# A change to a kernel

A Trainium2 kernel in raw Bass. Each change is traced through the code before it is run; then its result is given, and at the end why.

## The inputs

From the reference program:

~~~python
kernel_name = 'mk_audio_tower_d2_tok_audfeat768_r4_a84fa1'
~~~

The reference program's inputs, by name, type and shape:

~~~text
x: float32 [16, 256, 192]
L0_tok_w: float32 [192, 1]
L0_tok_b: float32 [1]
L0_attn_Wq: float32 [192, 192]
L0_attn_bq: float32 [192]
L0_attn_Wk: float32 [192, 192]
L0_attn_bk: float32 [192]
L0_attn_Wv: float32 [192, 192]
L0_attn_bv: float32 [192]
L0_attn_Wo: float32 [192, 192]
L0_attn_bo: float32 [192]
L0_attn_ws: float32 [16]
L0_attn_bs: float32 [1]
L0_ffn_W1: float32 [768, 192]
L0_ffn_b1: float32 [768]
L0_ffn_W2: float32 [192, 768]
L0_ffn_b2: float32 [192]
L0_ffn_s_gelu: float32 []
L0_ffn_s_out: float32 []
L1_attn_Wq: float32 [192, 192]
L1_attn_bq: float32 [192]
L1_attn_Wk: float32 [192, 192]
L1_attn_bk: float32 [192]
L1_attn_Wv: float32 [192, 192]
L1_attn_bv: float32 [192]
L1_attn_Wo: float32 [192, 192]
L1_attn_bo: float32 [192]
L1_ffn_W1: float32 [16, 192, 192]
L1_ffn_b1: float32 [16, 192]
L1_ffn_W2: float32 [16, 192, 192]
L1_ffn_b2: float32 [16, 192]
L1_ffn_Wg: float32 [16, 192]
L1_ffn_bg: float32 [16]
~~~

## The kernel

This version passes the check below. Parts that the changes do not touch are left out, as marked.

~~~python
from contextlib import ExitStack
import concourse.bass as bass
from concourse import mybir
F32 = mybir.dt.float32
BF16 = mybir.dt.bfloat16
I32 = mybir.dt.int32
U32 = mybir.dt.uint32
U8 = mybir.dt.uint8
ALU = mybir.AluOpType
ACT = mybir.ActivationFunctionType
AX = mybir.AxisListType
RMAX = bass.bass_isa.ReduceOp.max
B, N, D = 16, 256, 192
KEEP = int(round(N * 0.7))
TA = 128
TB = KEEP - TA
TILES = ((0, TA), (1, TB))
HEADS, HD = 12, 16
DA, DB = 128, D - 128
SLOTS = B + 2
ROWS = 2 * SLOTS
# ... lines 22 to 30 left out
WIDE = 256
EPS = 1e-5
HID = 4 * D
HT = HID // 128
# ... lines 35 to 44 left out
XS_ROWS = EXPERTS * CAP + (XT - CAP // 128) * 128
RW = 2 * D + 2
RING, TILE_RING, OUT_RING = 4, 12, 4
MAGIC = 1.5 * 2.0 ** 23
def build(nc, I, out):
    ctx = ExitStack()
    with ctx:
        def sb(name, shape, dt=F32):
            return ctx.enter_context(nc.sbuf_tensor(name, shape, dt))
        def sem(name):
            return ctx.enter_context(nc.semaphore(name))
# ... lines 56 to 68 stand in the diff
            size = 1
            for n in shape[1:]:
                size *= n
            a = shared[0:shape[0], carved[0]:carved[0] + size]
            carved[0] += size
            if len(shape) == 2:
                return a
            names = "abc"[:len(shape) - 1]
# ... lines 77 to 84 stand in the diff
        bs_col = sb("bs_col", [128, 1])
        head_of = sb("head_of", [128, 8])
        ws_place = sb("ws_place", [128, 4, 32])
# ... lines 88 to 97 stand in the diff
        diff = sb("diff", [128, ROWS])
        var = sb("var", [128, ROWS])
        std = sb("std", [128, ROWS])
        rstd = sb("rstd", [128, ROWS])
        newt = sb("newt", [128, ROWS])
        norm_wide = sb("norm_wide", [128, 2, WIDE])
        normed = norm_wide[:, :, 0:D]
        xT_wide = sb("xT_wide", [128, 2, WIDE])
# ... lines 106 to 110 left out
        bs_neg = sb("bs_neg", [128, 1])
        p_sb = [sb(f"p_sb{n}", [128, KEEP + WIDE]) for n in range(2)]
# ... lines 113 to 117 left out
        w1_store, w2_store = sb("w1_store", [128, 4 * RW]), sb("w2_store", [128, HT * D])
        w1q = w1_store[:, 0:2 * HID].rearrange("p (r h) -> p r h", r=2)
        w2f = w2_store[:, :].rearrange("p (c d) -> p c d", c=HT)
        w2q = sb("w2q", [128, HT, D], BF16)
# ... lines 122 to 129 left out
        w_inv = sb("w_inv", [128, 2])
# ... lines 131 to 134 left out
        fnorm = [norm_wide, sb("fnorm1", [128, 2, WIDE])]
        gelu = [pt_region[:, n * HW:(n + 1) * HW] for n in range(2)]
        HQ = HT * WIDE // 2
        hq = [pt_region[:, 2 * HW + n * HQ:2 * HW + (n + 1) * HQ].bitcast(BF16).rearrange("p (c t) -> p c t", c=HT)
              for n in range(2)]
        y_sb = shared[:, 3584:3584 + 2 * D]
        psum = ctx.enter_context(nc.psum_tensor("psum", [128, 8 * 512], F32))
# ... lines 142 to 147 stand in the diff
        xn3 = work[:, 0:2 * B * D].rearrange("p (k d) -> p k d", d=D)
        PT1 = ROUNDS * SLOTS1 * KEEP
        ctx1 = pt_region[:, 2 * PT1:2 * PT1 + ROUNDS * WIDE].rearrange("p (r t) -> p r t", t=WIDE)
        pt1 = [pt_region[:, n * PT1:(n + 1) * PT1].rearrange("p (r j t) -> p r j t", r=ROUNDS, j=SLOTS1) for n in range(2)]
        BLOCK = EXPERTS * D
        ew1, ew2 = (work[:, 2 * n * BLOCK:2 * (n + 1) * BLOCK].rearrange("p (r c) -> p r c", r=2) for n in range(2))
        FREE1 = 2 * PT1 + ROUNDS * WIDE
        stage = [part.rearrange("p (t c) -> p t c", t=2) for part in
# ... lines 156 to 219 left out
        xq = [sb(f"xq{n}", [128, 2, WIDE], BF16) for n in range(2)]
        xqT = [sb(f"xqT{n}", [128, 2, WIDE], BF16) for n in range(2)]
        carved[0] = 0
        q1 = [carve([128, ROUNDS, TP]) for n in range(2)]
        k1 = [carve([128, ROUNDS, TP]) for n in range(2)]
        v1 = [carve([128, HEADS, 32]) for n in range(2)]
        v1_tail = sb("v1_tail", [128, 2, HEADS, 32])
        peaks = sb("peaks", [128, ROUNDS, 256])
# ... lines 228 to 235 stand in the diff
        const_step = sem("const_step")
        ws_ready = sem("ws_ready")
# ... lines 238 to 249 stand in the diff
        resid_ready = sem("resid_ready")
        filled = sem("filled")
        stats_done = sem("stats_done")
# ... lines 253 to 255 left out
        normed_ready = sem("normed_ready")
# ... lines 257 to 285 left out
        w_scaled = sem("w_scaled")
        wq_step = sem("wq_step")
# ... lines 288 to 388 left out
        def staged(eng, step, lags, count=B, body=2):
            ahead, behind = lags
            first = -(-max(4, behind) // body) * body
            last = (count - ahead) // body * body
            for i in range(first):
                step(i, i % body)
            with eng.Fori(first // body, last // body) as j:
                for par in range(body):
                    step(body * j + par, par)
            for i in range(last, count + behind):
                step(i, i % body)
        def real(b, count=B):
            return not isinstance(b, int) or 0 <= b < count
        def need(eng, sem, value):
            if not isinstance(value, int) or value > 0:
                eng.wait_ge(sem, value)
        def load_tile(eng, i):
            row = eng.value_load(owner_i[i:i + 1, 1:2], min_val=0, max_val=XS_ROWS - 128)
            need(eng, ey_ready, i - TILE_RING + 1)
            eng.dma_start(xs[i % TILE_RING], xs_dram[bass.ds(row, 128), :]).then_inc(xs_loaded[i % TILE_RING], 16)
# ... lines 409 to 416 stand in the diff
            sp.dma_start(b1_col[:, :], I["L0_ffn_b1_cols"]).then_inc(wf_loaded, 16)
# ... lines 418 to 430 stand in the diff
                    sp.dma_start(wsrc[n][1][DB * h:DB * h + DB, :], I[f"L1_attn_W{name}"][DA:D, :]).then_inc(w1_loaded, 16)
            sp.dma_start(bv1[:, :], I["L1_attn_bv"].partition_broadcast(128)).then_inc(w1_loaded, 16)
            sp.wait_ge(w1_step, 2)
            sp.dma_start(wo1[:, 0, :], I["L1_attn_Wo"][0:DA, :]).then_inc(w1_loaded, 16)
            sp.dma_start(wo1[0:DB, 1, :], I["L1_attn_Wo"][DA:D, :]).then_inc(w1_loaded, 16)
            sp.dma_start(wo1[DB:DB + 1, 1, :], I["L1_attn_bo"].rearrange("(o d) -> o d", o=1)).then_inc(w1_loaded, 16)
            for j in range(4):
                for n, name in enumerate("qk"):
                    sp.dma_start(bqk1[n][32 * j:32 * j + HD, :],
                                 I[f"L1_attn_b{name}_cols"][HD * j:HD * j + HD, :]).then_inc(w1_loaded, 16)
            sp.wait_ge(w1_step, 2)
            sp.dma_start(wg[:, 0, :], I["L1_ffn_WgT"][0:DA, :]).then_inc(wg_loaded, 16)
            sp.dma_start(wg[0:DB, 1, :], I["L1_ffn_WgT"][DA:D, :]).then_inc(wg_loaded, 16)
            sp.dma_start(wg[DB:DB + 1, 1, :], I["L1_ffn_bg"].rearrange("(o d) -> o d", o=1)).then_inc(wg_loaded, 16)
            sp.wait_ge(pad_ready, 2)
            for lo in range(0, XS_ROWS, 2048):
                n = min(2048, XS_ROWS - lo) // 128
                sp.dma_start(xs_dram[lo:lo + 128 * n, :].rearrange("(j p) d -> p j d", p=128),
                             pad_row[:, :].unsqueeze(1).to_broadcast([128, n, RW])).then_inc(e_zeroed, 16)
            def load_expert(dst, loaded, r, wt, bias):
                lo, hi = ((0, DA), (DA, D))[r]
                sp.dma_start(dst[0:hi - lo, r, :].rearrange("p (e h) -> p e h", h=D),
                             I[wt][:, lo:hi, :].rearrange("e p h -> p e h")).then_inc(loaded, 16)
                if r:
                    sp.dma_start(dst[DB:DB + 1, 1, :], I[bias].rearrange("(o e) d -> o (e d)", o=1)).then_inc(loaded, 16)
            sp.wait_ge(resid_added, 2 * B)
            load_expert(ew2, ew2_loaded, 0, "L1_ffn_W2T", "L1_ffn_b2")
            sp.wait_ge(ew_blank, 1)
            load_expert(ew2, ew2_loaded, 1, "L1_ffn_W2T", "L1_ffn_b2")
            sp.wait_ge(xq_ready, B // 2)
            load_expert(ew1, ew1_loaded, 0, "L1_ffn_W1T", "L1_ffn_b1")
            sp.wait_ge(ew_blank, 2)
            load_expert(ew1, ew1_loaded, 1, "L1_ffn_W1T", "L1_ffn_b1")
            sp.wait_ge(tiles_ready, 1)
            for n in range(RING):
                sp.wait_ge(sent[n], 32 * B // RING)
            for i in range(0, XT, 2):
                load_tile(sp, i)
        @block.gpsimd
        def _(pool):
            step = [0]
            def chain(ins):
                step[0] += 1
                ins.then_inc(const_step, 1)
                pool.wait_ge(const_step, step[0])
# ... lines 476 to 491 stand in the diff
            pool.wait_ge(resid_blank, 2)
# ... lines 493 to 496 left out
            pool.tensor_copy(ident16[:, :], ident[:, :])
# ... lines 498 to 517 left out
            pool.iota(tok_idx[:, :], pattern=[[KEEP, B], [128, 2]], base=0, channel_multiplier=1).then_inc(e_consts, 1)
            pool.wait_ge(e_consts, 1)
            pool.affine_select(out=wrest[:, 0:128], in_=wrest[:, 0:128], compare_op=ALU.is_gt, fill=0.0,
                               base=0, pattern=[[1, 128]], channel_multiplier=-1).then_inc(e_consts, 1)
# ... lines 522 to 524 left out
            for n, value in enumerate((0.5, 1.0 / D, 0.25, EPS, -0.5, 1597463007.0, 1.5)):
                ins = pool.memset(tnum[:, n, :], value)
# ... lines 527 to 543 stand in the diff
                    k = 2 * (c + 1) + t
                    ins = pool.tensor_scalar(normed[0:rows, t, :], resid[0:rows, c + 1, t, :],
                                             mean[0:rows, k:k + 1], rstd[0:rows, k:k + 1], ALU.subtract, ALU.mult)
                ins.then_inc(normed_ready, 1)
            def pool_sums(b, g):
# ... lines 549 to 551 left out
                    pool.wait_ge(k_ready, b + 1)
                need(pool, scored, n - 3)
# ... lines 554 to 560 stand in the diff
                    if g == 1 and b + 1 < B:
                        pre_norm(b + 1)
# ... lines 563 to 569 left out
            for n in range(3):
# ... lines 571 to 580 left out
                for m in range(3):
                    rows = slice(DB, 128) if m == 1 else slice(0, DB)
                    chain1(pool.tensor_copy(by_head[3 if m < 2 else 4][rows], src[rows]))
                    chain1(pool.tensor_copy(taken, src))
                    if m < 2:
                        chain1(pool.tensor_tensor(rest, src, taken, ALU.subtract))
                        src = rest
            pool.sem_inc(w1_ready, 1)
            pool.wait_ge(args_pool, B * GROUPS)
            pool.wait_ge(resid_added, 2 * B)
            pool.memset(xn3[:, 1::2, :], 0.0).then_inc(qv_blank, 1)
            pool.memset(ctx1[:, :, :], 0.0)
            pool.memset(ew2[:, 1, :], 0.0).then_inc(ew_blank, 1)
            for n in range(2):
                pool.memset(eh[n][:, :], 0.0)
            for n in range(2):
                pool.memset(q1[n][:, :, :], 0.0)
# ... lines 598 to 606 left out
            def pair_norms(j, phase, rows=2):
                at = [0]
                cols = slice(0, 2 * rows)
# ... lines 610 to 647 left out
            def stage_index(c):
                if c >= RING:
                    pool.wait_ge(sent[c % RING], 32 * (c // RING))
                pool.tensor_copy(stage[c % RING][:, :, D + 1].bitcast(I32), tok_idx[:, 2 * c:2 * c + 2]).then_inc(idx_ready, 1)
            def send_rows(c):
# ... lines 653 to 656 left out
                for t, rows in TILES:
                    pool.indirect_dma_start(xs_dram[:, :],
                                            bass.IndirectOffsetOnAxis(ap=slot_i[0:rows, 2 * c + t:2 * c + t + 1], axis=0),
                                            stage[c % RING][0:rows, t, :], None).then_inc(sent[c % RING], 16)
# ... lines 661 to 679 left out
            for i in range(XT):
                pool.wait_ge(ey_ready, i + 1)
                pool.indirect_dma_start(rows_out, bass.IndirectOffsetOnAxis(ap=idx_col[:, i:i + 1], axis=0),
                                        ey[i % OUT_RING][:, :], None, bounds_check=B * KEEP - 1,
                                        oob_is_err=False).then_inc(y_sent[i % OUT_RING], 16)
            for n in range(OUT_RING):
                pool.wait_ge(y_sent[n], 16 * len(range(n, XT, OUT_RING)))
# ... lines 687 to 694 stand in the diff
            w = w0_loaded
            act.wait_ge(w0_blank, 1)
            for dst, wt, bias in ((wq0, "L0_attn_WqT", "L0_attn_bq"), (wk0, "L0_attn_WkT", "L0_attn_bk")):
                for r, (lo, hi) in enumerate(((0, DA), (DA, D))):
                    act.dma_start(dst[0:hi - lo, r, 0:D], I[wt][lo:hi, :]).then_inc(w, 16)
                    act.dma_start(dst[0:hi - lo, r, D:WIDE], I[wt][lo:hi, DA:D]).then_inc(w, 16)
                row = I[bias].rearrange("(o d) -> o d", o=1)
                act.dma_start(dst[DB:DB + 1, 1, 0:D], row).then_inc(w, 16)
                act.dma_start(dst[DB:DB + 1, 1, D:WIDE], row[:, DA:D]).then_inc(w, 16)
            for dst, wt, bias in ((wv0, "L0_attn_WvT", "L0_attn_bv"), (wo0, "L0_attn_WoT", "L0_attn_bo")):
                act.dma_start(dst[:, 0, :], I[wt][0:DA, :]).then_inc(w, 16)
                act.dma_start(dst[0:DB, 1, :], I[wt][DA:D, :]).then_inc(w, 16)
                act.dma_start(dst[DB:DB + 1, 1, :], I[bias].rearrange("(o d) -> o d", o=1)).then_inc(w, 16)
            act.preload_act_table_set("exp_and_others")
# ... lines 709 to 721 stand in the diff
            def exps(b, k):
                p, w = b * DUOS + k, duo(k)
                if k == 0:
                    need(act, ctx_psum, 2 * b - 2)
                act.wait_ge(turned, p + 1)
                act.activation(pt[b % 2][:, :, 256 * k:256 * k + 128 * w],
                               bank_pt[p % 2].rearrange("p (s c) -> p s c", s=2)[:, :, 0:128 * w],
                               ACT.Exp, bias=bs_neg[:, :], scale=1.0).then_inc(exp_done, 1)
# ... lines 730 to 744 left out
            def ffn_step(i, par):
                if real(i + 1):
# ... lines 747 to 749 left out
                    act.activation(fx[1 - par][:, :, :], bank_pre.rearrange("p (r t) -> p r t", r=2)[:, :, 0:KEEP],
                                   ACT.Copy).then_inc(f_xT_ready, 1)
                if real(i):
# ... lines 753 to 762 left out
                    act.activation(gelu[par].bitcast(I32), gelu[par], ACT.Copy, scale=inv_gelu[:, :]).then_inc(gelu_done, 1)
# ... lines 764 to 766 left out
            def xqT_out(c):
# ... lines 768 to 770 left out
                act.activation(xqT[c % 2][:, :, TP:WIDE], turned[:, :, TA:TP], ACT.Copy).then_inc(xqT_ready, 1)
            def qk_move(c, fill):
                bank = bank_out if fill else bank_pre
                act.wait_ge(qkv_psum, 4 * c + fill + 1)
                for col in range(2):
                    kind, r = ((0, col), (1, col), (col, 2))[fill]
                    dst, scale, bias = ((q1, x_pow, bq_pow), (k1, x_scale, bqk1[1]))[kind]
# ... lines 778 to 780 left out
            def scale_round(b, r):
# ... lines 782 to 784 left out
                act.activation(pt1[b % 2][:, r, :, :].rearrange("p (k s) t -> p k s t", s=2).bitcast(I32),
                               score_slots[(r + 1) % 2], ACT.Copy).then_inc(scaled1, 1)
# ... lines 787 to 793 left out
            def ctx1T_move(b):
                act.wait_ge(ctx1T_psum, b + 1)
                act.activation(ctxT_wide[:, :, 0:TP], bank_pre.rearrange("p (r t) -> p r t", r=2)[:, :, 0:TP],
                               ACT.Copy).then_inc(ctx1T_ready, 1)
            def stage_resid(c):
# ... lines 799 to 803 left out
                act.activation(stage[c % RING][:, :, D + 2:RW], resid[:, c + 1, :, :], ACT.Copy).then_inc(staged_in, 1)
            def gxT_move(b):
                act.wait_ge(gxT_psum, b + 1)
                act.activation(gate_xT[b][:, :, 0:TP], turn_banks[b].rearrange("p (r t) -> p r t", r=2)[:, :, 0:TP],
                               ACT.Copy).then_inc(gxT_ready, 1)
# ... lines 809 to 855 left out
            for i in range(XT + 1):
                if real(i, XT):
                    act.wait_ge(exT_psum, i + 1)
                    need(act, eh_psum, i - 1)
                    act.activation(exT[i % 2][:, :], bank_k[i % 2][:, 0:WIDE], ACT.Copy).then_inc(exT_ready, 1)
# ... lines 861 to 867 left out
        def _(dve):
# ... lines 869 to 873 left out
            for part in (ws_place[:, :, :], norm_wide[:, :, :], fnorm[1][:, :, :], xT_wide[:, :, :], ctx_wide[:, :, :], ctxT_wide[:, :, :],
                         p_sb[0][:, :], p_sb[1][:, :], v_sb[0][:, 1, :, :], v_sb[1][:, 1, :, :], v1_tail[:, :, :, :]):
# ... lines 876 to 881 left out
                dve.memset(v_sb[n][0:TB, 1, :, HD:VC], 1.0)
# ... lines 883 to 905 stand in the diff
                wlink[0] += 1
# ... lines 907 to 909 left out
            dve.tensor_reduce(w_max[:, 0:1], w1q[:, 0, :], AX.X, ALU.max, apply_absolute_value=True)
            wchain(dve.tensor_reduce(w_max[:, 2:3], w2f[:, :, :], AX.XY, ALU.max, apply_absolute_value=True))
            wchain(dve.tensor_reduce(w_max[0:DB, 1:2], w1q[0:DB, 1, :], AX.X, ALU.max, apply_absolute_value=True))
            dve.tensor_tensor(w_maxes[:, 0:1], w_max[:, 0:1], w_max[:, 1:2], ALU.max)
# ... lines 914 to 919 stand in the diff
            wchain(dve.tensor_tensor(y_scale[:, :], s_gelu[:, :], w_scale[:, 1:2], ALU.mult))
# ... lines 921 to 956 stand in the diff
                ins.then_inc(ln_step, 1)
                dve.wait_ge(ln_step, steps[0])
            def finish_stats(n):
                mE, mO, vE, vO = (stats[:, :, c] for c in (1, 4, 2, 5))
                dve.tensor_tensor(mean[:, :], mE, mO, ALU.add)
                dve.tensor_tensor(diff[:, :], mE, mO, ALU.subtract)
# ... lines 963 to 968 left out
                link(dve.reciprocal(rstd[:, :], std[:, :]))
                link(dve.tensor_tensor(newt[:, :], rstd[:, :], rstd[:, :], ALU.mult))
                link(dve.tensor_tensor(newt[:, :], newt[:, :], var[:, :], ALU.mult))
                link(dve.tensor_scalar(newt[:, :], newt[:, :], -0.5, 1.5, ALU.mult, ALU.add))
# ... lines 973 to 978 stand in the diff
                                bank_pre.rearrange("p (r t) -> p r t", r=2)[:, :, 0:KP]).then_inc(xT_ready, 1)
            def pre_q(c):
                dve.wait_ge(q_psum, c + 1)
                q = q_cols[c % 2]
                dve.tensor_copy(q[:, 0:UA], bank_pre[:, 0:KP])
                dve.tensor_copy(q[0:64, UA:UNITS], bank_pre[0:64, KP:KP + UB])
                dve.tensor_copy(q[64:128, UA:UNITS], bank_pre[64:128, KP + UB:2 * KP]).then_inc(q_ready, 1)
            def pre_k(c):
                dve.wait_ge(k_psum, c + 1)
                dve.tensor_copy(k_sb[c % 2][:, :], bank_k[c % 2][:, 0:2 * KP]).then_inc(k_ready, 1)
# ... lines 989 to 994 left out
            def dve_sums(b, g):
                n = b * GROUPS + g
                need(dve, scored, n - 3)
                sums(dve, arg_slot(n), bank_k[b % 2], q_cols[b % 2], g, 0, dve_units(g)).then_inc(args_dve, 1)
            def smax(b, k):
# ... lines 1000 to 1006 left out
                dve.scalar_tensor_tensor(p_sb[p % 2][:, 0:w * KEEP].rearrange("p (a s) -> p a s", s=KEEP), s, bs_col[:, :],
                                         top.unsqueeze(2).to_broadcast([128, w, KEEP]),
                                         ALU.add, ALU.subtract).then_inc(smax_done, 1)
# ... lines 1010 to 1031 left out
            def ctxT_out(b):
                dve.wait_ge(ctxT_psum, b + 1)
                dve.tensor_copy(ctxT_wide[:, :, 0:KP],
                                bank_out.rearrange("p (r t) -> p r t", r=2)[:, :, 0:KP]).then_inc(ctxT_ready, 1)
            def add_out(b):
# ... lines 1037 to 1042 left out
                tile_stats(b + 1).then_inc(resid_added, 1)
            def after_sums(b, g):
# ... lines 1045 to 1058 left out
                if real(b + 1):
# ... lines 1060 to 1062 left out
                        pre_q(b + 1)
                    if g == 11:
# ... lines 1065 to 1071 stand in the diff
            pre_v(0)
# ... lines 1073 to 1086 left out
            def ffn_step(i, par):
# ... lines 1088 to 1090 left out
                if real(i - 2):
# ... lines 1092 to 1101 left out
                    dve.tensor_scalar(y, y, MAGIC, MAGIC, ALU.add, ALU.subtract).then_inc(y_step, 1)
# ... lines 1103 to 1123 left out
            def norm_max(b, par):
                dve.wait_ge(pair_norm, b - par + 2)
# ... lines 1126 to 1145 left out
            dve.tensor_reduce(one_row[:, :], ident[:, HD::32], AX.X, ALU.add).then_inc(small1, 1)
# ... lines 1147 to 1158 left out
            def xq_make(c):
# ... lines 1160 to 1162 left out
                dve.tensor_scalar(x, x, 127.0, MAGIC, ALU.min, ALU.add).then_inc(xq_step, 1)
# ... lines 1164 to 1166 left out
                dve.tensor_scalar(xq[c % 2][:, :, D:WIDE], x[:, :, DA:D], MAGIC, None, ALU.subtract).then_inc(xq_ready, 1)
# ... lines 1168 to 1269 left out
            def last_norm():
                cols = slice(2, 4)
# ... lines 1272 to 1289 left out
            def route(b):
                gate_move(b)
                if real(b):
                    choose(b)
                place(b - 1)
# ... lines 1295 to 1297 left out
            for b in range(B):
# ... lines 1299 to 1326 left out
                if real(b + 2):
# ... lines 1328 to 1335 stand in the diff
            for b in range(B - 2, B + 1):
                route(b)
            rlink(dve.tensor_tensor(counts_i[:, :], carry[:, :], cap_e[:, :], ALU.subtract))
# ... lines 1339 to 1350 left out
            for i in range(XT + 4):
                if real(i - 2, XT):
                    dve.wait_ge(ehT_psum, i - 1)
                    dve.tensor_copy(ehT[i % 2][:, :], bank_pt[i % 2][:, 0:WIDE]).then_inc(ehT_ready, 1)
                if real(i - 4, XT):
# ... lines 1356 to 1360 left out
                    dve.tensor_tensor(ey[j % OUT_RING][:, :], xs[j % TILE_RING][:, D + 2:RW], out_banks[j % 2][:, 0:D],
# ... lines 1362 to 1383 stand in the diff
                pe.matmul(out, lhs[0], rhs[0], start=True, stop=False)
                return pe.matmul(out, lhs[1], rhs[1], start=False, stop=True)
            def turn_wide(bank, src):
                for r in range(2):
                    for t in range(2):
                        ins = pe.transpose(bank[:, r * WIDE + t * 128:r * WIDE + t * 128 + 128],
                                           src[:, t, 128 * r:128 * r + 128], ident[:, :])
                return ins
            def pre_turn(c):
                pe.wait_ge(normed_ready, c + 1)
                need(pe, v_ready, c)
                turn_wide(bank_pre, norm_wide).then_inc(xT_psum, 1)
# ... lines 1396 to 1427 left out
            def turn_duo(b, k):
                p = b * DUOS + k
                bank, src = bank_pt[p % 2], p_sb[p % 2]
# ... lines 1431 to 1450 left out
            def after_scores(b, g):
                if real(b - 1):
# ... lines 1453 to 1473 left out
                    if g == 11:
                        pe.wait_ge(ctx_ready, c + 1)
                        turn_wide(bank_out, ctx_wide).then_inc(ctxT_psum, 1)
# ... lines 1477 to 1506 left out
            def ffn_step(i, par):
                if real(i + 1):
# ... lines 1509 to 1511 left out
                    turn_wide(bank_pre, fnorm[1 - par]).then_inc(f_xT_psum, 1)
# ... lines 1513 to 1521 left out
                if real(i - 1):
# ... lines 1523 to 1526 left out
                    for t in range(2):
                        for c in range(HT):
                            ins = pe.matmul(bank_out[:, t * D:(t + 1) * D], hq[1 - par][:, c, t * TA:t * TA + TA], w2q[:, c, :],
                                            start=(c == 0), stop=(c == HT - 1))
                    ins.then_inc(y_psum, 1)
            pe.wait_ge(wq_step, 9)
            pe.wait_ge(hq_blank, 1)
            ffn_step(-1, 1)
            warm_up(12)
            staged(pe, ffn_step, (1, 1))
            def xq_turn(c):
                pe.wait_ge(xq_ready, c + 1)
                need(pe, ctx1_ready, c - 1)
                b16 = bank_out.bitcast(BF16)
# ... lines 1541 to 1550 left out
            def qk_mm(c, fill):
# ... lines 1552 to 1556 left out
                bank = bank_out if fill else bank_pre
                for col in range(2):
                    kind, r = ((0, col), (1, col), (col, 2))[fill]
# ... lines 1560 to 1605 left out
            def context1(b, r, out):
                for tail in range(2):
                    for j in range(4):
                        h = 4 * r + j
                        lhs = v1_tail[:, b % 2, h, :] if tail else v1[b % 2][:, h, :]
                        slot = TAIL1[j // 2] if tail else FIRST1[j]
# ... lines 1612 to 1614 left out
            def context_first(b):
# ... lines 1616 to 1620 left out
                context1(b, 1, bank_pre[:, KEEP:2 * KEEP]).then_inc(ctx1_psum, 1)
            def context_last(b):
# ... lines 1623 to 1626 left out
                context1(b, 2, bank_out[:, 0:KEEP]).then_inc(ctx1_psum, 1)
# ... lines 1628 to 1633 left out
            def ctx1_turn_back(b):
# ... lines 1635 to 1637 left out
                turn_wide(bank_pre, ctx_wide).then_inc(ctx1T_psum, 1)
            def project1(b):
                pe.wait_ge(ctx1T_ready, b + 1)
                for t in range(2):
                    ins = product(bank_pre[:, t * D:(t + 1) * D],
                                  [ctxT_wide[:, r, 128 * t:128 * t + 128] for r in range(2)], [wo1[:, r, :] for r in range(2)])
                ins.then_inc(proj1_psum, 1)
            def gate_turn(b):
# ... lines 1646 to 1650 left out
                turn_wide(turn_banks[b], stage[b % RING]).then_inc(gxT_psum, 1)
# ... lines 1652 to 1726 left out
            gate_turn(B - 3)
            context_turn(B - 1)
# ... lines 1729 to 1736 stand in the diff
            gate_mm(B - 1)
            prefix_mm(B - 2)
            prefix_mm(B - 1)
            def turn_tile(bank, src):
                pe.transpose(bank[:, 0:128], src[:, 0:128], ident[:, :])
                return pe.transpose(bank[:, 128:256], src[:, 128:256], ident[:, :])
# ... lines 1743 to 1751 left out
            for i in range(XT + 3):
                if real(i, XT):
                    at[i] = block_of(i)
                if real(i, XT):
                    pe.wait_ge(xs_loaded[i % TILE_RING], 16 * (i // TILE_RING + 1))
                    need(pe, exT_ready, i - 1)
                    turn_tile(bank_k[i % 2], xs[i % TILE_RING]).then_inc(exT_psum, 1)
                if real(i - 1, XT):
# ... lines 1760 to 1762 left out
                    product(bank_s[n][:, 0:D], halves(exT[n]), [ew1[:, r, bass.ds(at[i - 1], D)] for r in range(2)]).then_inc(eh_psum, 1)
                if real(i - 2, XT):
                    pe.wait_ge(eh_ready, i - 1)
                    need(pe, ehT_ready, i - 3)
                    turn_tile(bank_pt[i % 2], eh[i % 2]).then_inc(ehT_psum, 1)
                if real(i - 3, XT):
# ... lines 1769 to 1771 left out
                    product(out_banks[n][:, 0:D], halves(ehT[n]), [ew2[:, r, bass.ds(at[i - 3], D)] for r in range(2)]).then_inc(ey_psum, 1)
# ... lines 1773 to 1801 left out
~~~

## The check

Each version is built for the chip and then run in the instruction-level simulator with its race detector on. The run must end, and the outputs must be finite and agree with the reference within bounds. A version can fail by a data race, a semaphore race, a deadlock, NaN or inf, wrong values, a read of memory that it has not written, or a refusal by the build. The simulator fills memory that was never written with NaN and refuses most reads of bytes that still belong to an earlier tile.

## Change 1, to the kernel above

~~~diff
--- before.py
+++ after.py
@@ -56,13 +56,13 @@
         resid = sb("resid", [128, SLOTS, 2, D])
         work = sb("work", [128, 12288])
         x_all = work[:, 0:2 * B * D].rearrange("p (k d) -> p k d", d=D)
-        x_prod = work[:, 2 * B * D:4 * B * D].rearrange("p (k d) -> p k d", d=D)
-        cmp_junk = [work[:, 2 * B * D + 64 * n:2 * B * D + 64 * (n + 1)].bitcast(U8) for n in range(16)]
+        x_prod = [work[:, 2 * B * D + D * n:2 * B * D + D * (n + 1)] for n in range(8)]
+        MASKS = 4
+        above16 = [work[:, 2 * B * D + 8 * D + 192 * n:2 * B * D + 8 * D + 192 * (n + 1)].bitcast(BF16) for n in range(MASKS)]
         arg_slots = [work[:, n * UG * KEEP:(n + 1) * UG * KEEP] for n in range(4)]
         ctx_rows = work[:, 4 * UG * KEEP:4 * UG * KEEP + 3 * WIDE].rearrange("p (r t) -> p r t", t=WIDE)
         pt_region = sb("pt_region", [128, 9216])
         pt = [pt_region[:, 2 * n * PT_COLS:2 * (n + 1) * PT_COLS].rearrange("p (s c) -> p s c", s=2) for n in range(2)]
-        score_rows = pt_region[:, 0:B * N]
         shared = sb("shared", [128, 4352])
         carved = [0]
         def carve(shape):
@@ -77,8 +77,9 @@
             dims = {c: n for c, n in zip(names[1:], shape[2:])}
             return a.rearrange(f"p ({' '.join(names)}) -> p {' '.join(names)}", **dims)
         ident = sb("ident", [128, 128])
-        iota_keep = sb("iota_keep", [128, KEEP])
-        earlier = carve([128, 2, N])
+        iota_rel = carve([128, 2, KEEP])
+        later = carve([128, N])
+        minus16 = sb("minus16", [128, 1], BF16)
         tok_w = sb("tok_w", [128, D])
         tok_b = sb("tok_b", [128, 1])
         ws_col = sb("ws_col", [128, 1])
@@ -88,10 +89,7 @@
         wq0, wk0 = carve([128, 2, WIDE]), carve([128, 2, WIDE])
         wv0, wo0 = sb("wv0", [128, 2, D]), sb("wo0", [128, 2, D])
         tok_score = sb("tok_score", [128, 2 * B])
-        tok_rowsT = sb("tok_rowsT", [2 * B, 128])
         above = sb("above", [128, 2 * B])
-        ties = sb("ties", [128, 2 * B])
-        rank = sb("rank", [128, 2 * B])
         onehot = carve([128, 2, 2, KEEP])
         stats = sb("stats", [128, ROWS, 6])
         mean = sb("mean", [128, ROWS])
@@ -142,6 +140,8 @@
         bank_k0, bank_k1, bank_s0, bank_s1, bank_pta, bank_ptb, bank_pre, bank_out = (
             psum[:, 512 * n:512 * n + 512] for n in range(8))
         bank_k, bank_s, bank_pt = [bank_k0, bank_k1], [bank_s0, bank_s1], [bank_pta, bank_ptb]
+        row_banks, pick_banks, count_banks = [bank_k0, bank_k1, bank_s0, bank_s1], bank_pt, [bank_pre, bank_out]
+        ROWS_AHEAD = 2 * len(row_banks)
         score_banks = [psum[:, 1536 * n:1536 * n + 1536].rearrange("p (k c) -> p k c", c=512) for n in range(2)]
         score_slots = [banks[:, :, 0:2 * KEEP].rearrange("p k (s t) -> p k s t", s=2) for banks in score_banks]
         peakT = score_banks[1][:, :, 0:TP]
@@ -228,8 +228,8 @@
         peaks_tail = sb("peaks_tail", [128, ROUNDS, TA])
         out_banks = [bank_pre, bank_out]
         ffn_banks = [[bank_k[0], bank_k[1], bank_s[0]], [bank_s[1], bank_pt[0], bank_pt[1]]]
-        scores_dram = nc.dram_tensor("scores_dram", (2 * B, 128), F32, kind="Internal").ap()
-        x_loaded = sem("x_loaded")
+        x_loaded = [sem(f"x_loaded{n}") for n in range(4)]
+        tok_loaded = sem("tok_loaded")
         small_loaded = sem("small_loaded")
         w0_loaded = sem("w0_loaded")
         consts = sem("consts")
@@ -238,12 +238,9 @@
         w0_blank = sem("w0_blank")
         dots_done = sem("dots_done")
         scores_ready = sem("scores_ready")
-        scoresT_psum = sem("scoresT_psum")
-        scoresT_ready = sem("scoresT_ready")
-        scores_stored = sem("scores_stored")
-        rows_loaded = sem("rows_loaded")
+        row_psum = sem("row_psum")
         compared = sem("compared")
-        rank_ready = sem("rank_ready")
+        counted = sem("counted")
         onehot_ready = sem("onehot_ready")
         picked = sem("picked")
         resid_blank = sem("resid_blank")
@@ -409,8 +406,8 @@
         @block.sync
         def _(sp):
             xv = I["x"].rearrange("b (t p) d -> p (b t) d", p=128)
-            for n in range(4):
-                sp.dma_start(x_all[:, 8 * n:8 * n + 8, :], xv[:, 8 * n:8 * n + 8, :]).then_inc(x_loaded, 16)
+            for n in (0, 2):
+                sp.dma_start(x_all[:, 8 * n:8 * n + 8, :], xv[:, 8 * n:8 * n + 8, :]).then_inc(x_loaded[n], 16)
             for r, (lo, hi) in enumerate(((0, DA), (DA, D))):
                 sp.dma_start(w1q[0:hi - lo, r, :], I["L0_ffn_W1T"][lo:hi, :]).then_inc(wf_loaded, 16)
             sp.dma_start(w2f[:, :, :], I["L0_ffn_W2T"].rearrange("(c p) d -> p c d", p=128)).then_inc(wf_loaded, 16)
@@ -418,13 +415,6 @@
             sp.dma_start(b2_row[:, :], I["L0_ffn_b2"].partition_broadcast(128)).then_inc(wf_loaded, 16)
             sp.dma_start(s_gelu[:, :], I["L0_ffn_s_gelu"].partition_broadcast(128)).then_inc(wf_loaded, 16)
             sp.dma_start(s_out[:, :], I["L0_ffn_s_out"].partition_broadcast(128)).then_inc(wf_loaded, 16)
-            sp.wait_ge(scoresT_ready, 1)
-            sp.dma_start(scores_dram, tok_rowsT[:, :]).then_inc(scores_stored, 16)
-            sp.wait_ge(scores_stored, 16)
-            flat = scores_dram.rearrange("k p -> (k p)")
-            for n in range(4):
-                cols = slice(n * B * N // 4, (n + 1) * B * N // 4)
-                sp.dma_start(score_rows[:, cols], flat[cols].partition_broadcast(128)).then_inc(rows_loaded, 16)
             for n, name in enumerate("qkv"):
                 sp.dma_start(wsrc[n][0][:, :], I[f"L1_attn_W{name}"][0:DA, :]).then_inc(w1_loaded, 16)
                 for h in range(2):
@@ -476,16 +466,18 @@
             chain(pool.memset(ident[:, :], 0.0))
             chain(pool.affine_select(out=ident[:, :], in_=ident[:, :], compare_op=ALU.not_equal, fill=1.0,
                                      base=0, pattern=[[-1, 128]], channel_multiplier=1))
-            pool.iota(iota_keep[:, :], pattern=[[1, KEEP]], base=0, channel_multiplier=0,
+            pool.iota(iota_rel[:, :, :], pattern=[[-128, 2], [1, KEEP]], base=0, channel_multiplier=-1,
                       allow_small_or_imprecise_dtypes=True)
-            chain(pool.memset(earlier[:, :, :], 1.0))
-            chain(pool.affine_select(out=earlier[:, :, :], in_=earlier[:, :, :], compare_op=ALU.is_gt, fill=0.0,
-                                     base=0, pattern=[[128, 2], [-1, N]], channel_multiplier=1))
+            pool.memset(minus16[:, :], -1.0)
+            chain(pool.memset(later[:, :], 1.0))
+            chain(pool.affine_select(out=later[:, :], in_=later[:, :], compare_op=ALU.is_gt, fill=0.0,
+                                     base=0, pattern=[[1, N]], channel_multiplier=-1))
             chain(pool.memset(head_of[:, :], 1.0))
             chain(pool.affine_select(out=head_of[:, :], in_=head_of[:, :], compare_op=ALU.is_ge, fill=0.0,
                                      base=0, pattern=[[-HD, 8]], channel_multiplier=1))
             pool.affine_select(out=head_of[:, :], in_=head_of[:, :], compare_op=ALU.is_ge, fill=0.0,
                                base=HD - 1, pattern=[[HD, 8]], channel_multiplier=-1).then_inc(consts, 1)
+            pool.memset(ctx_rows[:, :, :], 0.0)
             pool.memset(resid[:, :, 1, :], 0.0).then_inc(resid_blank, 1)
             pool.wait_ge(resid_blank, 1)
             pool.memset(w1q[DB:128, 1, :], 0.0).then_inc(resid_blank, 1)
@@ -527,17 +519,6 @@
             ins.then_inc(tnum_ready, 1)
             pool.wait_ge(w_maxed, 1)
             pool.partition_all_reduce(w_all[:, :], w_maxes[:, :], 128, RMAX).then_inc(w_alled, 1)
-            pool.wait_ge(w_scaled, 1)
-            quant = [0]
-            def qchain(ins):
-                quant[0] += 1
-                ins.then_inc(wq_step, 1)
-                pool.wait_ge(wq_step, quant[0])
-            for rows, w, m, o in ((DA, w1q[:, 0, :], 0, w1q[:, 0, :]), (DB, w1q[0:DB, 1, :], 0, w1q[0:DB, 1, :]),
-                                  (128, w2f[:, :, :], 1, w2q[:, :, :])):
-                qchain(pool.tensor_scalar(w, w, w_inv[0:rows, m:m + 1], -127.0, ALU.mult, ALU.max))
-                qchain(pool.tensor_scalar(w, w, 127.0, MAGIC, ALU.min, ALU.add))
-                qchain(pool.tensor_scalar(o, w, MAGIC, None, ALU.subtract))
             def pre_norm(c):
                 need(pool, xT_psum, c)
                 for t, rows in TILES:
@@ -554,7 +535,6 @@
                 sums(pool, arg_slot(n), k_sb[b % 2], q_cols[b % 2], g, dve_units(g), units(g)).then_inc(args_pool, 1)
             pool.wait_ge(picked, B + 2)
             pool.wait_ge(ln_step, 7)
-            pre_norm(0)
             for b in range(B):
                 for g in range(GROUPS):
                     pool_sums(b, g)
@@ -687,8 +667,11 @@
         @block.scalar
         def _(act):
             sd = small_loaded
-            act.dma_start(tok_w[:, :], I["L0_tok_w"].rearrange("d o -> (d o)").partition_broadcast(128)).then_inc(sd, 16)
-            act.dma_start(tok_b[:, :], I["L0_tok_b"].partition_broadcast(128)).then_inc(sd, 16)
+            act.dma_start(tok_w[:, :], I["L0_tok_w"].rearrange("d o -> (d o)").partition_broadcast(128)).then_inc(tok_loaded, 16)
+            act.dma_start(tok_b[:, :], I["L0_tok_b"].partition_broadcast(128)).then_inc(tok_loaded, 16)
+            xv = I["x"].rearrange("b (t p) d -> p (b t) d", p=128)
+            for n in (1, 3):
+                act.dma_start(x_all[:, 8 * n:8 * n + 8, :], xv[:, 8 * n:8 * n + 8, :]).then_inc(x_loaded[n], 16)
             act.dma_start(bs_col[:, :], I["L0_attn_bs"].partition_broadcast(128)).then_inc(sd, 16)
             for h in range(8):
                 act.dma_start(ws_col[HD * h:HD * h + HD, :], I["L0_attn_ws"].rearrange("(d o) -> d o", o=1)).then_inc(sd, 16)
@@ -709,13 +692,29 @@
             act.wait_ge(filled, 1)
             act.wait_ge(resid_blank, 1)
             act.sem_inc(resid_ready, 2)
-            with act.Fori(0, B // 2) as i:
-                for par in range(2):
-                    b = 2 * i + par
-                    act.wait_ge(picked, b + 3)
-                    for t, rows in TILES:
-                        ins = act.activation(resid[0:rows, b + 1, t, :], bank_k[par][0:rows, t * D:(t + 1) * D], ACT.Copy)
-                    ins.then_inc(resid_ready, 1)
+            def pick_move(b):
+                act.wait_ge(picked, b + 3)
+                for t, rows in TILES:
+                    ins = act.activation(resid[0:rows, b + 1, t, :], pick_banks[b % 2][0:rows, t * D:(t + 1) * D], ACT.Copy)
+                ins.then_inc(resid_ready, 1)
+            def w_round(w, inv):
+                act.activation(w.bitcast(I32), w, ACT.Copy, scale=inv).then_inc(wq_step, 1)
+            for b in range(10):
+                pick_move(b)
+            act.wait_ge(w_scaled, 1)
+            w_round(w1q[:, 0, :], w_inv[:, 0:1])
+            pick_move(10)
+            w_round(w1q[0:DB, 1, :], w_inv[0:DB, 0:1])
+            pick_move(11)
+            w_round(w2_store[:, :], w_inv[:, 1:2])
+            pick_move(12)
+            act.wait_ge(wq_step, 3)
+            act.activation(w1q[:, 0, :], w1q[:, 0, :].bitcast(I32), ACT.Copy).then_inc(wq_step, 1)
+            pick_move(13)
+            act.activation(w1q[0:DB, 1, :], w1q[0:DB, 1, :].bitcast(I32), ACT.Copy).then_inc(wq_step, 1)
+            pick_move(14)
+            act.activation(w2q[:, :, :].rearrange("p c d -> p (c d)"), w2_store[:, :].bitcast(I32), ACT.Copy).then_inc(wq_step, 1)
+            pick_move(15)
             act.wait_ge(var_ready, 1)
             act.activation(std[:, :], var[:, :], ACT.Sqrt).then_inc(std_ready, 1)
             act.preload_act_table_set("exp_and_others")
@@ -883,23 +882,63 @@
             for h in range(2):
                 dve.memset(v1_tail[64 * h:64 * h + TB, :, h::2, HD:HD + 1], 1.0)
             dve.sem_inc(norm_used, 2)
-            dve.wait_ge(small_loaded, 16 * 11)
-            dve.tensor_scalar(bs_neg[:, :], bs_col[:, :], -1.0, None, ALU.mult)
-            for n in range(2):
-                dve.tensor_scalar(p_sb[n][:, 2 * KEEP:KEEP + WIDE], p_sb[n][:, 2 * KEEP:KEEP + WIDE], bs_col[:, :], None, ALU.add)
-            dve.wait_ge(x_loaded, 16 * 4)
-            for k in range(2 * B):
-                ins = dve.tensor_tensor_reduce(x_prod[:, k, :], x_all[:, k, :], tok_w[:, :], 1.0, 0.0,
-                                               ALU.mult, ALU.add, tok_score[:, k:k + 1])
-            ins.then_inc(dots_done, 1)
-            dve.wait_ge(dots_done, 1)
-            dve.tensor_scalar(tok_score[:, :], tok_score[:, :], tok_b[:, :], None, ALU.add).then_inc(scores_ready, 1)
+            def small_consts():
+                dve.wait_ge(small_loaded, 16 * 9)
+                dve.tensor_scalar(bs_neg[:, :], bs_col[:, :], -1.0, None, ALU.mult)
+                for n in range(2):
+                    dve.tensor_scalar(p_sb[n][:, 2 * KEEP:KEEP + WIDE], p_sb[n][:, 2 * KEEP:KEEP + WIDE], bs_col[:, :], None, ALU.add)
+                for j in range(4):
+                    ins = dve.tensor_scalar(ws_place[:, j, j::4], head_of[:, :], ws_col[:, :], None, ALU.mult)
+                ins.then_inc(ws_ready, 1)
+            def dots(n):
+                dve.wait_ge(x_loaded[n], 16)
+                for k in range(8 * n, 8 * n + 8):
+                    ins = dve.tensor_tensor_reduce(x_prod[k % 8], x_all[:, k, :], tok_w[:, :], 1.0, 0.0,
+                                                   ALU.mult, ALU.add, tok_score[:, k:k + 1])
+                ins.then_inc(dots_done, 1)
+                dve.wait_ge(dots_done, n + 1)
+                dve.tensor_scalar(tok_score[:, 8 * n:8 * n + 8], tok_score[:, 8 * n:8 * n + 8], tok_b[:, :], None,
+                                  ALU.add).then_inc(scores_ready, 1)
+            def compare(i):
+                dve.wait_ge(row_psum, i + 1)
+                need(dve, counted, i - MASKS + 1)
+                row = row_banks[i // 2 % len(row_banks)][:, i % 2 * N:i % 2 * N + N]
+                m = above16[i % MASKS]
+                dve.scalar_tensor_tensor(m[:, 0:N], row, tok_score[:, 2 * i:2 * i + 1], later[:, :], ALU.is_gt, ALU.mult,
+                                         accum_out=above[:, 2 * i:2 * i + 1])
+                dve.scalar_tensor_tensor(m[:, N:N + 128], row[:, 128:N], tok_score[:, 2 * i + 1:2 * i + 2], later[:, 0:128],
+                                         ALU.is_gt, ALU.mult, accum_out=above[:, 2 * i + 1:2 * i + 2]).then_inc(compared, 1)
+            def choose_rows(i):
+                dve.wait_ge(counted, i + 1)
+                dve.wait_ge(picked, i + 1)
+                for t in range(2):
+                    ins = dve.tensor_scalar(onehot[:, i % 2, t, :], iota_rel[:, t, :], above[:, 2 * i + t:2 * i + t + 1],
+                                            count_banks[i % 2][:, t:t + 1], ALU.subtract, ALU.is_equal)
+                ins.then_inc(onehot_ready, 1)
+            def tile_stats(slot):
+                for t, rows in TILES:
+                    ins = dve.bn_stats(stats[0:rows, 2 * slot + t, :], resid[0:rows, slot, t, :])
+                return ins
+            def pick_stats(i):
+                dve.wait_ge(resid_ready, i + 3)
+                tile_stats(i + 1).then_inc(stats_done, 1)
+            dve.wait_ge(tok_loaded, 16 * 2)
             dve.wait_ge(consts, 1)
-            for j in range(4):
-                ins = dve.tensor_scalar(ws_place[:, j, j::4], head_of[:, :], ws_col[:, :], None, ALU.mult)
-            ins.then_inc(ws_ready, 1)
-            dve.wait_ge(scoresT_psum, 1)
-            dve.tensor_copy(tok_rowsT[:, :], bank_out[0:2 * B, 0:128]).then_inc(scoresT_ready, 1)
+            dots(0)
+            dots(1)
+            compare(0)
+            compare(1)
+            dots(2)
+            compare(2)
+            choose_rows(0)
+            compare(3)
+            choose_rows(1)
+            dots(3)
+            for i in range(4, 8):
+                compare(i)
+                choose_rows(i - 2)
+                pick_stats(i - 4)
+            small_consts()
             dve.wait_ge(wf_loaded, 16 * 7)
             wlink = [0]
             def wchain(ins):
@@ -914,6 +953,9 @@
             dve.tensor_copy(w_maxes[:, 1:2], w_max[:, 2:3]).then_inc(w_maxed, 1)
             dve.reciprocal(inv_gelu[:, :], s_gelu[:, :])
             wchain(dve.reciprocal(inv_out[:, :], s_out[:, :]))
+            compare(8)
+            choose_rows(6)
+            pick_stats(4)
             dve.wait_ge(w_alled, 1)
             wchain(dve.tensor_scalar(w_scale[:, :], w_all[:, :], 1.0 / 127.0, None, ALU.mult))
             wchain(dve.reciprocal(w_inv[:, :], w_scale[:, :]))
@@ -921,36 +963,12 @@
             dve.tensor_tensor(y_scale[:, :], y_scale[:, :], inv_out[:, :], ALU.mult)
             wchain(dve.tensor_scalar(b2_row[:, :], b2_row[:, :], inv_out[:, :], None, ALU.mult))
             dve.sem_inc(w_scaled, 1)
-            def tile_stats(slot):
-                for t, rows in TILES:
-                    ins = dve.bn_stats(stats[0:rows, 2 * slot + t, :], resid[0:rows, slot, t, :])
-                return ins
-            def pick_step(i, par):
+            for i in range(9, B + 4):
                 if real(i):
-                    for t in range(2):
-                        k = 2 * i + t
-                        row = score_rows[:, bass.ds(i * N, N)]
-                        me = tok_score[:, bass.ds(k, 1)]
-                        dve.tensor_scalar(cmp_junk[4 * par + 2 * t][:, 0:N], row, me, None, ALU.is_gt, ALU.add,
-                                          accum_out=above[:, bass.ds(k, 1)])
-                        ins = dve.scalar_tensor_tensor(cmp_junk[4 * par + 2 * t + 1][:, 0:N], row, me, earlier[:, t, :],
-                                                       ALU.is_equal, ALU.mult, accum_out=ties[:, bass.ds(k, 1)])
-                    ins.then_inc(compared, 1)
-                    dve.wait_ge(compared, i + 1)
-                    dve.tensor_tensor(rank[:, bass.ds(2 * i, 2)], above[:, bass.ds(2 * i, 2)], ties[:, bass.ds(2 * i, 2)],
-                                      ALU.add).then_inc(rank_ready, 1)
-                if real(i - 3):
-                    dve.wait_ge(resid_ready, i)
-                    tile_stats(i - 2).then_inc(stats_done, 1)
-                if real(i):
-                    dve.wait_ge(picked, i + 1)
-                    dve.wait_ge(rank_ready, i + 1)
-                    for t in range(2):
-                        ins = dve.tensor_scalar(onehot[:, par % 2, t, :], iota_keep[:, :], rank[:, bass.ds(2 * i + t, 1)],
-                                                None, ALU.is_equal)
-                    ins.then_inc(onehot_ready, 1)
-            dve.wait_ge(rows_loaded, 16 * 4)
-            staged(dve, pick_step, (0, 3), B, 4)
+                    compare(i)
+                if real(i - 2):
+                    choose_rows(i - 2)
+                pick_stats(i - 4)
             steps = [0]
             def link(ins):
                 steps[0] += 1
@@ -973,6 +991,10 @@
                 link(dve.tensor_tensor(rstd[:, :], rstd[:, :], newt[:, :], ALU.mult))
             dve.wait_ge(stats_done, B)
             finish_stats(1)
+            for t, rows in TILES:
+                ins = dve.tensor_scalar(normed[0:rows, t, :], resid[0:rows, 1, t, :], mean[0:rows, 2 + t:3 + t],
+                                        rstd[0:rows, 2 + t:3 + t], ALU.subtract, ALU.mult)
+            ins.then_inc(normed_ready, 1)
             def pre_xT(c):
                 dve.wait_ge(xT_psum, c + 1)
                 dve.tensor_copy(xT_wide[:, :, 0:KP],
@@ -1065,7 +1087,6 @@
                         pre_k(b + 1)
                     if g == 16:
                         pre_v(b + 1)
-            dve.memset(ctx_rows[:, :, :], 0.0)
             pre_xT(0)
             pre_q(0)
             pre_k(0)
@@ -1328,8 +1349,8 @@
                     xq_make(b + 2)
             route(TAIL)
             ctx1_divide(B - 1)
+            route(B - 3)
             norm4(B - 2)
-            route(B - 3)
             add_out1(B - 1)
             last_norm()
             norm4(B - 1)
@@ -1362,22 +1383,41 @@
                                       ALU.add).then_inc(ey_ready, 1)
         @block.tensor
         def _(pe):
-            pe.wait_ge(scores_ready, 1)
+            def spread(i):
+                pe.wait_ge(scores_ready, i // 4 + 1)
+                need(pe, compared, (i - ROWS_AHEAD) // 2 * 2 + 2)
+                bank = row_banks[i // 2 % len(row_banks)]
+                for t in range(2):
+                    ins = pe.transpose(bank[:, i % 2 * N + 128 * t:i % 2 * N + 128 * t + 128],
+                                       tok_score[:, 2 * i + t:2 * i + t + 1].to_broadcast([128, 128]), ident[:, :])
+                ins.then_inc(row_psum, 1)
+            def count(i):
+                pe.wait_ge(compared, i + 1)
+                need(pe, onehot_ready, i - 1)
+                m, out = above16[i % MASKS], count_banks[i % 2]
+                pe.matmul(out[:, 0:1], m[:, 0:128], minus16[:, :], start=True, stop=True)
+                pe.matmul(out[:, 1:2], m[:, 128:N], minus16[:, :], start=True, stop=False)
+                pe.matmul(out[:, 1:2], m[:, N:N + 128], minus16[:, :], start=False, stop=True).then_inc(counted, 1)
+            def pick(b):
+                pe.wait_ge(onehot_ready, b + 1)
+                pe.wait_ge(resid_ready, b + 1)
+                for t, rows in TILES:
+                    for h in range(2):
+                        ins = pe.matmul(pick_banks[b % 2][0:rows, t * D:(t + 1) * D], onehot[:, b % 2, h, t * TA:t * TA + rows],
+                                        x_all[:, 2 * b + h, :], start=(h == 0), stop=(h == 1))
+                ins.then_inc(picked, 1)
             pe.wait_ge(consts, 1)
-            pe.transpose(bank_out[0:2 * B, 0:128], tok_score[:, :], ident[:, :]).then_inc(scoresT_psum, 1)
             pe.sem_inc(picked, 2)
-            with pe.Fori(0, B // 2) as i:
-                for par in range(2):
-                    b = 2 * i + par
-                    pe.wait_ge(onehot_ready, b + 1)
-                    pe.wait_ge(resid_ready, b + 1)
-                    for t, rows in TILES:
-                        for h in range(2):
-                            ins = pe.matmul(bank_k[par][0:rows, t * D:(t + 1) * D],
-                                            onehot[:, par, h, t * TA:t * TA + rows],
-                                            x_all[:, bass.ds(2 * b + h, 1), :].rearrange("p o d -> p (o d)"),
-                                            start=(h == 0), stop=(h == 1))
-                    ins.then_inc(picked, 1)
+            for i in range(8):
+                spread(i)
+            for i in range(B + 1):
+                if real(i):
+                    count(i)
+                if i % 2 and real(i + 8):
+                    spread(i + 7)
+                    spread(i + 8)
+                if real(i - 1):
+                    pick(i - 1)
             pe.wait_ge(w0_loaded, 16 * 18)
             pe.wait_ge(ws_ready, 1)
             def product(out, lhs, rhs):
@@ -1729,8 +1769,8 @@
             gate_mm(B - 3)
             prefix_mm(B - 4)
             ctx1_turn_back(B - 1)
+            project1(B - 1)
             gate_turn(B - 2)
-            project1(B - 1)
             gate_mm(B - 2)
             prefix_mm(B - 3)
             gate_turn(B - 1)
~~~

### Trace

1. The diff, in order.
- Work area: `x_prod` becomes 8 slices of 192, `above16` four BF16 masks; `score_rows` goes.
- Constants: `iota_keep`, `earlier` become `iota_rel`, `later`, `minus16`; `tok_rowsT`, `ties`, `rank` go.
- PSUM: `row_banks` = k0, k1, s0, s1; `pick_banks` = pta, ptb; `count_banks` = pre, out.
- Semaphores: four `x_loaded`, `tok_loaded`, `row_psum`, `counted`; the DRAM round trip's semaphores go.
- SP: x groups 0 and 2 only; the scores DMAs go.
- Pool: new iota and masks, `memset(ctx_rows)` early; the nine-step `qchain` and `pre_norm(0)` go.
- ACT: groups 1 and 3, unrolled `pick_move`, weight rounding on `wq_step`.
- DVE: `dots`, `compare`, `choose_rows`, `pick_stats`, `small_consts`, the first norm; `memset(ctx_rows)` goes; `route(B - 3)` moves.
- PE: `spread`, `count`, `pick`; `project1(B - 1)` moves before `gate_turn(B - 2)`.

2. Space. `x_all` is work[0:6144], `x_prod` 6144..7680, `above16` 7680..8448. A mask is 192 F32 = 384 BF16 = N + 128, which is what `compare` writes. The printed carves come to 358 + 256 + 1024 + 716 = 2354 of 4352, 102 more than before. The start of `ctx_rows` depends on UG, whose line is left out. `g == 16` is a tested group, so there are probably at least 17 groups, but UG stays unseen.

3. Is the rank right? `later[p, j]` is 1 for j > p. For token s, `above` counts later tokens with a greater score. The matmul with -1 gives minus the count of earlier tokens that s beats. Rank = s + above - beaten. `iota_rel` is k - 128t - p = k - s, so `iota_rel - above == count` holds at k = s + above - beaten. Tile 1 adds `m[:, 128:N]` and `m[:, N:N + 128]` in one start/stop group. Ties resolve by position. All are small integers, exact in fp32. The values are right.

4. Operands. `choose_rows` takes one pointer scalar from SBUF and one from PSUM, both F32; the Trainium skill's VectorE scalar-operand text asks only that two such scalars share a dtype. `compare` has one PSUM tensor and one SBUF tensor. The `count` matmuls are BF16 by BF16 into F32. Nothing illegal shows.

5. Semaphores at the first trips. `dots(0)` and `dots(1)` give `scores_ready` 2, so PE can do `spread(0)` to `spread(7)`. The bank-reuse need is (i-8)//2*2+2: 0 at i=7, 2 at i=8. `compare(0)` needs `row_psum` 1. `count(0)` needs `compared` 1. At PE i=1, `spread(8)` needs `scores_ready` 3, given by `dots(2)`, which DVE runs before `choose_rows(0)`. `pick(0)` needs `onehot_ready` 1 and `resid_ready` 1 (2 already from ACT). `choose_rows(2)` needs `picked` 3 = 2 + `pick(0)`. The chain moves.

6. Middle and last. `compare(8)` needs `counted` 5, meaning `count(4)` is done, so mask 0 is free. ACT runs ten `pick_move` and then waits `w_scaled`; DVE incs that after `pick_stats(4)` and before its i=9 trip, so there is no cycle. At DVE i=14 `pick_stats(10)` needs `resid_ready` 13, from `pick_move(10)` behind one `w_round`. The last `pick_stats(15)` is at i=19. `spread` covers 8..15 at i=1,3,5,7. It closes.

7. Could PE write a bank that DVE reads? `spread(1)` writes cols 256:512 of bank_k0 while `compare(0)` waits only for `row_psum` 1. The bytes are disjoint. DVE runs `dots(1)`, eight reductions, between `scores_ready` 1 and `compare(0)`, while PE needs four transposes for spreads 0 and 1. An overlap in time is unlikely, but no semaphore forbids it. For i ≥ 8 the spreads run several trips ahead of their compares. This stays a possible fault on some schedule.

8. Other buffers. `onehot` reuse waits `picked` i+1, so `pick(i-2)` is done. `count` waits `onehot_ready` i-1, so the bank two back has been read. `above` is read after `counted`, which follows `compared`. `small_loaded` now gets 9 increments and `small_consts` waits 16*9.

9. The removed Pool block. `qchain` did three operations for each of three weights: 9 increments of `wq_step`. ACT now does `w_round` three times (`.then_inc(wq_step, 1)`), giving 3, then waits `wq_step` 3, then does three conversions, giving 6. No other printed line increments it.

10. Who waits on it? PE, before the layer 0 FFN, has `pe.wait_ge(wq_step, 9)`, followed by `pe.wait_ge(hq_blank, 1)` and `ffn_step(-1, 1)`. No diff hunk touches that line: the PE hunks are the opening of the tensor block and the tail at `gate_turn`. Could left-out lines supply the missing three? They are unchanged, and in the old kernel the nine Pool increments alone met the 9; extra increments would have let PE pass before `w2q` was finished. The value therefore stops at 6, on every schedule.

11. Consequence. PE never starts the FFN, so `f_xT_psum` never rises. ACT stops in `ffn_step` at its copy of `bank_pre`, `y_psum` never comes, and DVE stalls with it. Pool stops in `pair_norms` and SP at its wait for `xq_ready` `B // 2`, which does not arrive.

12. Remaining places. `pre_norm(0)` moved to DVE: `finish_stats` ends on a linked wait, then the norm incs `normed_ready` once, and Pool's `pre_norm(b + 1)` supplies the rest. `project1(B - 1)` before `gate_turn(B - 2)` depends on ACT's order of `ctx1T_move` and `gxT_move`, which is left out. The run does not reach it.

13. Weighing. The certain fault is the wait for 9 against 6 increments. The shared-bank question in step 7 comes earlier but needs unfavourable timing. The forecast is that the run will hang with PE at `wq_step` 9.

Verdict before the run: it deadlocks (chance of passing: 3 in 100).

### Result

The version failed with a data race.

~~~text
PsumBankConflict: PSUM bank conflict (core 0): DVE READ(psum) and the earlier PE WRITE(psum) both use PSUM bank 0, partitions 0-31, and nothing orders them: the earlier instruction is PE instruction #4 and engine DVE is only synchronized with PE instructions through #2.
Prior Instruction I-8385 :  PE Matmult out=[dt.float32@psum_set+384:[[4096, 128], [1, 128]]] in=[dt.float32@ident_set:[[128, 128], [1, 128]], dt.float32@tok_score_set+3:[[32, 128], [0, 128]]] start_tensor_calc=True stop_tensor_calc=True is_transpose=True tile_size=(128, 128) tile_position=(0, 0)  update:S[row_psum]++1
Current Instruction I-4467 : DVE TensorScalarPtr wait:S[row_psum]>=1 out=[dt.bfloat16@work_set+15360:[[24576, 128], [1, 256]], dt.float32@above_set:[[32, 128], [1, 1]]] in=[dt.float32@psum_set:[[4096, 128], [1, 256]], dt.float32@tok_score_set:[[32, 128], [1, 1]], dt.float32@shared_set+358:[[4352, 128], [1, 256]]] op0=AluOpType.is_gt reverse0=False op1=AluOpType.mult reverse1=False apply_transpose=False is_tensor_scalar_addr=False is_scalar_tensor_tensor=True is_tensor_tensor_scan=False negate_second_output=False 
~~~

## Trying a fix

Step 7 found it: `spread(1)`'s transpose at `psum_set+384` is PE #4, while `compare(0)` waits `row_psum>=1`, covering PE only through #2. The compare needs the bank's whole pair. Steps 9 and 10 found the second slip: `wq_step` ends at 6, PE waits for 9.

~~~diff
--- before.py
+++ after.py
@@ -901,5 +901,5 @@
                                   ALU.add).then_inc(scores_ready, 1)
             def compare(i):
-                dve.wait_ge(row_psum, i + 1)
+                dve.wait_ge(row_psum, i // 2 * 2 + 2)
                 need(dve, counted, i - MASKS + 1)
                 row = row_banks[i // 2 % len(row_banks)][:, i % 2 * N:i % 2 * N + N]
@@ -1570,5 +1570,5 @@
                                             start=(c == 0), stop=(c == HT - 1))
                     ins.then_inc(y_psum, 1)
-            pe.wait_ge(wq_step, 9)
+            pe.wait_ge(wq_step, 6)
             pe.wait_ge(hq_blank, 1)
             ffn_step(-1, 1)
~~~

Both spreads of a bank now precede either compare, and the next pair in that bank already waits for both compares. No cycle appears: `spread(1)` needs only `scores_ready` 1, and `compare(8)` waits for 10, given at PE trip 1. The six ACT increments meet the FFN wait. The remaining risk is the reordered tail and buffers placed by left-out lines, which the earlier stops hid; the pass is still the likelier end. Chance of passing: 80 in 100.

The patched version produced NaN or inf.

~~~text
NonfiniteError: psum has 1269 nan elements, 2.581787109375%
~~~

### A second try, on top of the first

The first patch held: the race is gone, the run passes the FFN wait, and a hidden fault shows. `w_round` leaves int32 bits in `w2_store`; the last conversion writes only `w2q`, so negative integers stay there and read as F32 are NaN. The old Pool block left rounded floats. `w1q` is converted in place. The 1269 NaN lie among 49152 = 128 * 384 elements, which fits `gxT_move` if TP is 192: 13 pad tokens times about 193 columns, half negative. Likely the left-out `stage` list reuses `w2_store`, whose pad rows `gate_turn` transposes. The repair can leave floats in `w2_store`. Converting it in place, then copying to `w2q`, mends this at the source whoever reuses it; PE must then wait for seven.

~~~diff
--- before.py
+++ after.py
@@ -714,6 +714,8 @@
             act.activation(w1q[0:DB, 1, :], w1q[0:DB, 1, :].bitcast(I32), ACT.Copy).then_inc(wq_step, 1)
             pick_move(14)
-            act.activation(w2q[:, :, :].rearrange("p c d -> p (c d)"), w2_store[:, :].bitcast(I32), ACT.Copy).then_inc(wq_step, 1)
+            act.activation(w2_store[:, :], w2_store[:, :].bitcast(I32), ACT.Copy).then_inc(wq_step, 1)
             pick_move(15)
+            act.wait_ge(wq_step, 6)
+            act.activation(w2q[:, :, :].rearrange("p c d -> p (c d)"), w2_store[:, :], ACT.Copy).then_inc(wq_step, 1)
             act.wait_ge(var_ready, 1)
             act.activation(std[:, :], var[:, :], ACT.Sqrt).then_inc(std_ready, 1)
@@ -1570,5 +1572,5 @@
                                             start=(c == 0), stop=(c == HT - 1))
                     ins.then_inc(y_psum, 1)
-            pe.wait_ge(wq_step, 6)
+            pe.wait_ge(wq_step, 7)
             pe.wait_ge(hq_blank, 1)
             ffn_step(-1, 1)
~~~

No negative integer bits remain in `w2_store`, and integers up to 127 pass through F32 to BF16 exactly. ACT waits for its own sixth increment before reading the floats, and the seventh releases PE, so the counts close without a cycle. The reuse of `w2_store` is inferred from the element counts, and the reordered tail may still hide a fault; the arithmetic fits closely, so a pass is likely. Chance of passing: 85 in 100.

The patched version passed the check.

The passing run confirms that the pair wait, the PE wait for `wq_step` and the float rewrite of `w2_store` suffice together; none was tested alone, and the patched version was not run on a chip. The patch cures all three faults. It adds one ACT conversion and puts the write of `w2q` behind `pick_move(15)`. That `stage` lies over `w2_store` remains a guess at left-out lines; if so, clearing its pad rows would also do.

## Why change 1 failed

The Trainium skill's PSUM page gives the rule: guard by bank and 32-partition quadrant, since accesses to disjoint columns still collide. Before the change the compares read SBUF rows loaded by DMA, so no TensorE write could meet them.

The wait on `wq_step` has its own rule: a wait for more increments than are ever given cannot end. The nine Pool steps used to meet it.

The NaN fault rests on another rule: a buffer that holds int32 bits need not be finite when read as F32, because a small negative integer has the exponent bits of a NaN. The old Pool steps kept F32 values in `w2f`, with MAGIC added, so stale rows stayed finite.

A chip could be harmed by the first fault too: the same page reports a hardware error and mostly wrong data for the reader when a TensorE write and a VectorE read overlap. Whether they overlap on a given chip run is a matter of timing.

The trace in hindsight. Step 7 reached the exact pair, then discounted it: "The bytes are disjoint" and "An overlap in time is unlikely, but no semaphore forbids it." Disjoint bytes are no defence in one bank and quadrant, and the detector asks for a semaphore order, not for actual overlap. The report was due at the first `compare`, whatever `dots(1)` takes. Step 13 ranked this as needing "unfavourable timing" and put the hang first. That ranking is the error.

Steps 9 and 10 are sound by arithmetic, but the hang itself was never seen: the first run stopped before that wait, and both tries changed it.

The trace missed the third fault. Step 8 checked buffer reuse and step 9 counted the increments of the new rounding, but neither asked what `w_round(w2_store[:, :], w_inv[:, 1:2])` leaves behind once `w2q` is written. The two parts of `w1q` are turned back to floats in place; `w2_store` was not. The lines that place `stage` are left out, so its reuse of those bytes could only be suspected. The counts in step 6 hold: `counted` 5 for `compare(8)` and `resid_ready` 13 for `pick_stats(10)`. So do the 9 increments of `small_loaded` in step 8.

To carry over. When two producer steps share one PSUM bank, check that every TensorE write into the bank and quadrants that a reader on another engine uses is ordered either before the read or after it, not only the writes to the reader's own columns. Where no chain of waits gives that order, expect the race detector to report the pair, however unlikely the overlap in time. When a buffer is rewritten with integer bits, ask what a later F32 reader of the same bytes would find.
